# A change to a kernel

A Trainium2 kernel in raw Bass. Each change is traced through the code before it is run; then its result is given, and at the end why.

## The reference

~~~python
import numpy as np
import jax
import jax.numpy as jnp
def _softmax(x, axis=-1):
    return jax.nn.softmax(x, axis=axis)
def _gelu(x):
    return jax.nn.gelu(x, approximate=True)
def _silu(x):
    return jax.nn.silu(x)
def _sigmoid(x):
    return jax.nn.sigmoid(x)
def _layernorm(x, axis=-1, eps=1e-05):
    m = jnp.mean(x, axis=axis, keepdims=True)
    v = jnp.var(x, axis=axis, keepdims=True)
    return (x - m) / jnp.sqrt(v + eps)
def _scatter_add(tgt, idx, src, axis=0):
    return tgt.at[idx].add(src)
def _segment_sum(src, seg, n):
    return jax.ops.segment_sum(src, seg, n)
kernel_name = 'mk_prb_d1_jaxref_r4_4ef713'
def setup_inputs(seed: int=0):
    np.random.seed(seed)
    _w = jnp.asarray
    def _L0_attn_setup():
        import jax, jax.numpy as jnp
        import numpy as np
        H = 1024
        D = H // 4
        key = jax.random.key(seed)
        k1, k2, k3, k4, k5 = jax.random.split(key, 5)
        x = jax.random.normal(k1, (4, 1024, H), dtype=jnp.float32)
        s_in = 1.0 / np.sqrt(H)
        Wqkv = jax.random.normal(k2, (H, 3 * D), dtype=jnp.float32) * s_in
        bqkv = jax.random.normal(k3, (3 * D,), dtype=jnp.float32) * 0.01
        Wo = jax.random.normal(k4, (D, H), dtype=jnp.float32) * (1.0 / np.sqrt(D))
        bo = jax.random.normal(k5, (H,), dtype=jnp.float32) * 0.01
        return {'x': x, 'Wqkv': Wqkv, 'bqkv': bqkv, 'Wo': Wo, 'bo': bo}
    _L0_attn_in = _L0_attn_setup()
    def _L0_ffn_setup():
        import jax, jax.numpy as jnp
        import numpy as np
        HIDDEN = 1024
        INTER = 2752
        def _ternary_quantize(w):
            scale = jnp.mean(jnp.abs(w))
            return jnp.clip(jnp.round(w / scale), -1.0, 1.0) * scale
        key = jax.random.key(seed)
        kx, kg, ku, kd = jax.random.split(key, 4)
        x = jax.random.normal(kx, (2, 512, HIDDEN), dtype=jnp.float32)
        w_gate = _ternary_quantize(jax.random.normal(kg, (INTER, HIDDEN), dtype=jnp.float32) * 0.02)
        w_up = _ternary_quantize(jax.random.normal(ku, (INTER, HIDDEN), dtype=jnp.float32) * 0.02)
        w_down = _ternary_quantize(jax.random.normal(kd, (HIDDEN, INTER), dtype=jnp.float32) * 0.02)
        return {'x': x, 'w_gate': w_gate, 'w_up': w_up, 'w_down': w_down}
    _L0_ffn_in = _L0_ffn_setup()
    _d = {'L0_attn_x': _L0_attn_in['x'], 'L0_attn_Wqkv': _L0_attn_in['Wqkv'], 'L0_attn_bqkv': _L0_attn_in['bqkv'], 'L0_attn_Wo': _L0_attn_in['Wo'], 'L0_attn_bo': _L0_attn_in['bo'], 'L0_ffn_w_gate': _L0_ffn_in['w_gate'], 'L0_ffn_w_up': _L0_ffn_in['w_up'], 'L0_ffn_w_down': _L0_ffn_in['w_down']}
    _x0 = _d['L0_attn_x']
    _d['L0_attn_x'] = jax.random.normal(jax.random.fold_in(jax.random.key(seed), 1), (4, 512, 1024), dtype=_x0.dtype)
    del _x0
    return _d
def reference(L0_attn_x, L0_attn_Wqkv, L0_attn_bqkv, L0_attn_Wo, L0_attn_bo, L0_ffn_w_gate, L0_ffn_w_up, L0_ffn_w_down):
    def _L0_attn_ref(x, Wqkv, bqkv, Wo, bo):
        import jax, jax.numpy as jnp
        import numpy as np
        H = 1024
        D = H // 4
        B, S, C = x.shape
        d = C // 4
        qkv = jnp.einsum('bsc,cf->bsf', x, Wqkv) + bqkv
        qkv = qkv.reshape(B, S, 3, d)
        q, k, v = (qkv[:, :, 0], qkv[:, :, 1], qkv[:, :, 2])
        scale = 1.0 / jnp.sqrt(jnp.float32(d)).astype(x.dtype)
        attn = jnp.einsum('bqd,bkd->bqk', q, k) * scale
        attn = jax.nn.softmax(attn, axis=-1)
        out = jnp.einsum('bqk,bkd->bqd', attn, v)
        return jnp.einsum('bqd,dc->bqc', out, Wo) + bo
    def _L0_ffn_ref(x, w_gate, w_up, w_down):
        import jax, jax.numpy as jnp
        import numpy as np
        HIDDEN = 1024
        INTER = 2752
        def _ternary_quantize(w):
            scale = jnp.mean(jnp.abs(w))
            return jnp.clip(jnp.round(w / scale), -1.0, 1.0) * scale
        xf = x.astype(jnp.float32) / 128.0
        gate = jnp.einsum('bsh,ih->bsi', xf, w_gate)
        up = jnp.einsum('bsh,ih->bsi', xf, w_up)
        inter = jax.nn.silu(gate) * up
        inter_q = jnp.trunc(jnp.clip(inter * 128.0, -128.0, 127.0)).astype(jnp.int8)
        down = jnp.einsum('bsi,hi->bsh', inter_q.astype(jnp.float32), w_down)
        out = jnp.trunc(jnp.clip(down * 128.0, -128.0, 127.0)).astype(jnp.int8)
        return out
    x = L0_attn_x
    xn = _layernorm(x, axis=-1)
    x = x + _L0_attn_ref(xn, L0_attn_Wqkv, L0_attn_bqkv, L0_attn_Wo, L0_attn_bo) + _L0_ffn_ref(xn, L0_ffn_w_gate, L0_ffn_w_up, L0_ffn_w_down)
    return x
_drawn_inputs = setup_inputs
def setup_inputs(seed=0):
    import zlib
    import numpy as np
    out = dict(_drawn_inputs(seed))
    spreads = {}
    factors = {'L0_attn_bqkv': 5.074, 'L0_attn_bo': 5.771}
    for name, (base, spread) in spreads.items():
        noise = np.random.default_rng([zlib.crc32(name.encode()), seed]).standard_normal(out[name].shape)
        drawn = base * np.exp(spread * noise) if base else spread * noise
        out[name] = jnp.asarray(drawn.astype(out[name].dtype))
    for name, factor in factors.items():
        out[name] = (out[name] * factor).astype(out[name].dtype)
    return out
~~~

## The kernel

This version passes the check below. Parts that the changes do not touch are left out, as marked.

~~~python
from contextlib import ExitStack
import concourse.bass as bass
from concourse import mybir
ALU = mybir.AluOpType
ACT = mybir.ActivationFunctionType
F32 = mybir.dt.float32
F16 = mybir.dt.float16
AX_X = mybir.AxisListType.X
ABSMAX = bass.bass_isa.ReduceOp.absmax
P = 128
W_UNIT = 8192.0
X_UNIT = 1024.0
ROUND = 2.0 ** 23
TINY = 1e-30
EPS = 1e-5
ACT_Q = 128.0
def build(nc, x_tok, x_feat, w_qkv, b_qk, b_v, w_gu, w_gu_last, w_down, w_o, b_o, out):
    TOK, H = x_tok.shape
    KT = H // P
    CH = 512
    B = TOK // CH
    TT = CH // P
    NF = w_qkv.shape[1]
    DT = NF // 3
    D = DT * P
    NI = w_gu.shape[0]
    HALF = P // 2
    IT = NI + 1
    HT = H // P
    SOFT = float(D) ** -0.5
    GU = KT * P
    DN = IT * P
    with ExitStack() as ctx:
        def sb(name, shape, dt):
            return ctx.enter_context(nc.sbuf_tensor(name, shape, dt))
        def sem(name):
            return ctx.enter_context(nc.semaphore(name))
        xn = sb("xn", [P, B, 2, KT, CH], F16)
        act_q = sb("act_q", [P, IT, TOK], F16)
        attn_t = sb("attn_t", [P, DT, TOK], F32)
        gu_in = sb("gu_in", [P, 2, GU], F32)
        gu_hi = sb("gu_hi", [P, 2, 2, KT, P], F16)
        gu_lo = sb("gu_lo", [P, 2, 2, KT, P], F16)
        sig = sb("sig", [P, 2, CH], F32)
        mag = sb("mag", [P, 2, CH], F32)
        sgn = sb("sgn", [P, 2, CH], F16)
        rnd = sb("rnd", [P, CH], F32)
        tmp = sb("tmp", [P, CH], F32)
# ... lines 49 to 57 left out
        to_unit_n = sb("to_unit_n", [P, 2, 2], F32)
        unit = sb("unit", [P, 2, 2], F32)
        descale = sb("descale", [P, 2, 2], F32)
        stats = sb("stats", [P, TT, 2, 6], F32)
        mean_var = sb("mean_var", [P, TT, 2], F32)
        std = sb("std", [P, TT], F32)
        rstd = sb("rstd", [P, TT], F32)
# ... lines 65 to 73 left out
        def in_a(n):
            place[0] += n
            assert place[0] <= IT * TOK // 2
            return a32[:, place[0] - n:place[0]]
# ... lines 78 to 87 left out
        def in_xn(b):
            return xn[:, b, :, :, :].rearrange("p a k s -> p (a k s)")
        dn_in = in_xn(0).bitcast(F32)[:, 0:DN]
        wo_in = in_xn(0).bitcast(F32)[:, DN:DN + 2 * DT * P].rearrange("p (b d c) -> p b d c", b=2, d=DT)
        dn_hi = [in_xn(1 + i)[:, 0:DN].rearrange("p (i c) -> p i c", i=IT) for i in range(2)]
        dn_lo = [in_xn(1 + i)[:, DN:2 * DN].rearrange("p (i c) -> p i c", i=IT) for i in range(2)]
# ... lines 94 to 96 left out
        ps = ctx.enter_context(nc.psum_tensor("ps", [P, 8, CH], F32))
# ... lines 98 to 101 left out
        wo_in_ok = [sem(f"wo_in_ok{i}") for i in range(2)]
        xf_in_ok = [sem(f"xf_in_ok{i}") for i in range(2)]
        stored = [sem(f"stored{i}") for i in range(2)]
        wmax_ok, gmax_ok, wtop_ok, winv_ok, scales_ok = (
            sem("wmax_ok"), sem("gmax_ok"), sem("wtop_ok"), sem("winv_ok"), sem("scales_ok"))
        whi_ok, werr_ok, wlo_ok = sem("whi_ok"), sem("werr_ok"), sem("wlo_ok")
        stats_ok, mv_ok, std_ok, rstd_ok, rstd_x_ok, norm_ok = (
            sem("stats_ok"), sem("mv_ok"), sem("std_ok"), sem("rstd_ok"), sem("rstd_x_ok"), sem("norm_ok"))
        xt_ready, xhi_ok, xlo_ok = sem("xt_ready"), sem("xhi_ok"), sem("xlo_ok")
        qk_ready, qk_ok, v_ready, v_ok = sem("qk_ready"), sem("qk_ok"), sem("v_ready"), sem("v_ok")
        s_ready, max_ok, bias_ok, exp_ok = sem("s_ready"), sem("max_ok"), sem("bias_ok"), sem("exp_ok")
        inv_ok, prob_ok, pt_ready, pt_ok = sem("inv_ok"), sem("prob_ok"), sem("pt_ready"), sem("pt_ok")
        pv_ready, attn_ok = sem("pv_ready"), sem("attn_ok")
        gu_ready, silu_ok, inter_ok, mag_ok, sgn_ok = (
            sem("gu_ready"), sem("silu_ok"), sem("inter_ok"), sem("mag_ok"), sem("sgn_ok"))
        rnd_ok, over_ok, floor_ok, signed_ok, q_ok = (
            sem("rnd_ok"), sem("over_ok"), sem("floor_ok"), sem("signed_ok"), sem("q_ok"))
        dn_ready, res_ok, out_ok, bo_ok = sem("dn_ready"), sem("res_ok"), sem("out_ok"), sem("bo_ok")
        JOBS_B = IT * B
        QKV_B = 1
        DN_B = 1 + IT
        def parts(blk):
            return 2 * blk + (NF - 2)
        block = ctx.enter_context(nc.Block())
        @block.sync
        def _(sp):
            def load_x(b):
                for half in range(2):
                    sp.dma_start(x_in[:, 2 * half:2 * half + 2, :],
                                 x_tok[bass.ds(b * CH + half * 2 * P, 2 * P), :].rearrange("(t p) h -> p t h", p=P)
                                 ).then_inc(x_in_ok[half], 16)
            load_x(0)
            sp.dma_start(wqkv_in, w_qkv.rearrange("p f n -> p (f n)")).then_inc(wqkv_in_ok, 16)
            sp.dma_start(bqk[:, :], b_qk).then_inc(small_in, 16)
            sp.dma_start(bo[:, :], b_o).then_inc(small_in, 16)
            sp.dma_start(bv, b_v.partition_broadcast(P)).then_inc(small_in, 16)
            sp.dma_start(gu_in[:, :, :], w_gu[0]).then_inc(gu_in_ok, 16)
            with sp.Fori(1, B) as b:
                sp.wait_ge(xt_ready, b * TT)
                load_x(b)
            with sp.Fori(1, NI) as t:
                sp.wait_ge(wlo_ok, parts(t + QKV_B))
                sp.dma_start(gu_in[:, :, :], w_gu[bass.ds(t, 1)].rearrange("a p g n -> p (a g) n")).then_inc(gu_in_ok, 16)
            sp.wait_ge(wlo_ok, parts(NI + QKV_B))
            sp.dma_start(gu_in[:, 0, :], w_gu_last).then_inc(gu_in_ok, 16)
            sp.wait_ge(gu_ready, NI * B + 1)
            sp.dma_start(dn_in, w_down[0]).then_inc(dn_in_ok, 16)
            sp.dma_start(wo_in[:, 0, :, :], w_o[0]).then_inc(wo_in_ok[0], 16)
            sp.wait_ge(gu_ready, NI * B + B)
            sp.dma_start(xf_in[0], x_feat[0]).then_inc(xf_in_ok[0], 16)
            def load_down(h, par):
                sp.wait_ge(wlo_ok, parts(h + DN_B))
                sp.dma_start(dn_in, w_down[bass.ds(h, 1)].rearrange("a p n -> p (a n)")).then_inc(dn_in_ok, 16)
                sp.dma_start(wo_in[:, par, :, :],
                             w_o[bass.ds(h, 1)].rearrange("a p d c -> p (a d) c")).then_inc(wo_in_ok[par], 16)
                sp.dma_start(xf_in[par], x_feat[bass.ds(h, 1)].rearrange("a p n -> p (a n)")).then_inc(xf_in_ok[par], 16)
            def store(h, par):
                for c in range(B):
                    sp.wait_ge(out_ok, B * h + (c + 1))
                    sp.dma_start(out[bass.ds(h, 1)].rearrange("a p n -> p (a n)")[:, c * CH:(c + 1) * CH],
                                 out_sb[par][:, c * CH:(c + 1) * CH]).then_inc(stored[par], 16)
            load_down(1, 1)
            store(0, 0)
            with sp.Fori(0, (HT - 1 - 1) // 2) as pair:
                h = pair * 2 + 1
                load_down(h + 1, 0)
                store(h, 1)
                load_down(h + 2, 1)
                store(h + 1, 0)
            store(HT - 1, 1)
            for par in range(2):
                sp.wait_ge(stored[par], 16 * B * HT // 2)
        @block.gpsimd
        def _(pool):
            nc.gpsimd.memset(ident[:, :], 0.0).then_inc(ident0, 1)
            nc.gpsimd.memset(eps[:, :], EPS).then_inc(eps_ok, 1)
            pool.wait_ge(ident0, 1)
            nc.gpsimd.affine_select(out=ident[:, :], in_=ident[:, :], compare_op=ALU.not_equal, fill=1.0,
                                    base=0, pattern=[[-1, P]], channel_multiplier=1).then_inc(ident_ok, 1)
            for n in range(1 + IT + HT):
                pool.wait_ge(wmax_ok, n + 1)
                nc.gpsimd.partition_all_reduce(gmax[:, :], wmax[:, :], P, ABSMAX).then_inc(gmax_ok, 1)
        @block.tensor
        def _(pe):
            def xpart(b, part, k, lo, n):
                if isinstance(b, int):
                    return xn[:, b, part, k, lo:lo + n]
                return xn[:, bass.ds(b, 1), part, k, lo:lo + n].rearrange("p a s -> p (a s)")
            def transposes(b, after=True):
                for t in range(TT):
                    pe.wait_ge(norm_ok, b * TT + (t + 1))
                    if t >= 2:
                        pe.wait_ge(xhi_ok, b * TT + (t - 1))
                        pe.wait_ge(xlo_ok, b * TT + (t - 1))
                    for k in range(KT):
                        mm = nc.tensor.transpose(ps[:, 2 * (t % 2) + k // 4, (k % 4) * P:(k % 4 + 1) * P],
                                                 x_in[:, t, k * P:(k + 1) * P], ident[:, :])
                    mm.then_inc(xt_ready, 1)
# ... lines 200 to 223 left out
            def scores(b):
                pe.wait_ge(qk_ok, b * 4 + 4)
                for t in range(TT):
                    for d in range(DT):
                        mm = nc.tensor.matmul(ps[:, 4 + t, :], q_t[:, d, t * P:(t + 1) * P], k_t[:, d, :],
                                              start=(d == 0), stop=(d == DT - 1))
                    mm.then_inc(s_ready, 1)
            def attend(b):
                for t in range(TT):
                    pe.wait_ge(prob_ok, b * TT + (t + 1))
                    for j in range(TT):
                        mm = nc.tensor.transpose(ps[:, 4 + t, j * P:(j + 1) * P],
                                                 prob[:, t, j * P:(j + 1) * P], ident[:, :])
                    mm.then_inc(pt_ready, 1)
                pe.wait_ge(pt_ok, b * TT + TT)
                pe.wait_ge(v_ok, b * TT + TT)
                for d in range(DT):
                    for j in range(TT):
                        mm = nc.tensor.matmul(ps[:, d, :], v[:, j, d * P:(d + 1) * P], prob_t[:, j, :],
                                              start=(j == 0), stop=(j == TT - 1))
                    mm.then_inc(pv_ready, 1)
            pe.wait_ge(ident_ok, 1)
            transposes(0)
            pe.wait_ge(wlo_ok, NF)
            queries_keys(0)
            pe.wait_ge(qk_ok, 4)
            values(0)
            with pe.Fori(0, B - 1) as b:
                scores(b)
                pe.wait_ge(v_ok, b * TT + TT)
                transposes(b + 1)
                queries_keys(b + 1)
                pe.wait_ge(qk_ok, b * 4 + 8)
                attend(b)
                values(b + 1)
                pe.wait_ge(attn_ok, b * DT + DT)
            scores(B - 1)
            attend(B - 1)
            def gate_up(t, par, first=False):
                pe.wait_ge(wlo_ok, parts(t + (QKV_B + 1)))
                for c in range(B):
                    if not first:
                        pe.wait_ge(inter_ok, B * t + (c + 1 - B))
                    for g in range(2):
                        for k in range(KT):
                            nc.tensor.matmul(ps[:, 2 * c + g, :], gu_hi[:, par, g, k, :], xn[:, c, 0, k, :],
                                             start=(k == 0), stop=False)
                            nc.tensor.matmul(ps[:, 2 * c + g, :], gu_hi[:, par, g, k, :], xn[:, c, 1, k, :],
                                             start=False, stop=False)
                            mm = nc.tensor.matmul(ps[:, 2 * c + g, :], gu_lo[:, par, g, k, :], xn[:, c, 0, k, :],
                                                  start=False, stop=(k == KT - 1))
                    mm.then_inc(gu_ready, 1)
            pe.wait_ge(attn_ok, B * DT)
            gate_up(0, 0, first=True)
            with pe.Fori(0, (NI - 1) // 2) as pair:
                t = pair * 2 + 1
                gate_up(t, 1)
                gate_up(t + 1, 0)
            pe.wait_ge(wlo_ok, parts(IT + QKV_B))
            for c in range(B):
                pe.wait_ge(inter_ok, B * NI + (c + 1 - B))
                for k in range(KT):
                    nc.tensor.matmul(ps[:, 2 * c, :], gu_hi[:, 1, 0, k, :], xn[:, c, 0, k, :],
                                     start=(k == 0), stop=False)
                    nc.tensor.matmul(ps[:, 2 * c, :], gu_hi[:, 1, 0, k, :], xn[:, c, 1, k, :],
                                     start=False, stop=False)
                    mm = nc.tensor.matmul(ps[:, 2 * c, :], gu_lo[:, 1, 0, k, :], xn[:, c, 0, k, :],
                                          start=False, stop=(k == KT - 1))
                mm.then_inc(gu_ready, 1)
            def down(h, par, first=False):
                pe.wait_ge(wlo_ok, parts(h + (DN_B + 1)))
                for c in range(B):
                    if first:
                        pe.wait_ge(inter_ok, B * NI + (c + 1))
                    else:
                        pe.wait_ge(res_ok, B * h + (c + 1 - B))
                        pe.wait_ge(sgn_ok, B * h + (JOBS_B + c + 1 - B))
                    if first:
                        pe.wait_ge(q_ok, B * NI + (c + 1))
                    for i in range(IT):
                        n = P if i < NI else HALF
                        nc.tensor.matmul(ps[:, 2 * c, :], dn_hi[par][0:n, i, :], act_q[0:n, i, c * CH:(c + 1) * CH],
                                         start=(i == 0), stop=False)
                        nc.tensor.matmul(ps[:, 2 * c, :], dn_lo[par][0:n, i, :], act_q[0:n, i, c * CH:(c + 1) * CH],
                                         start=False, stop=(i == IT - 1))
                    if c == 0:
                        pe.wait_ge(wo_in_ok[par], wo_count[0])
                    for d in range(DT):
                        mm = nc.tensor.matmul(ps[:, 2 * c + 1, :], wo_in[:, par, d, :],
                                              attn_t[:, d, c * CH:(c + 1) * CH],
                                              start=(d == 0), stop=(d == DT - 1))
                    mm.then_inc(dn_ready, 1)
            wo_count = [16]
            down(0, 0, first=True)
            with pe.Fori(0, (HT - 1 - 1) // 2) as pair:
                h = pair * 2 + 1
                wo_count[0] = 8 * h + 8
                down(h, 1)
                wo_count[0] = 8 * h + 24
                down(h + 1, 0)
            wo_count[0] = 16 * HT // 2
            down(HT - 1, 1)
        @block.vector
        def _(dve):
            def block_max(blk, src, loaded, count):
                dve.wait_ge(loaded, count)
                nc.vector.tensor_reduce(wmax[:, :], src, AX_X, ALU.max, apply_absolute_value=True).then_inc(wmax_ok, 1)
            def block_scales(blk, par, one, to_value0, to_value1):
                dve.wait_ge(gmax_ok, blk + 1)
# ... lines 333 to 347 left out
            def part_error(done, hi, scale, w):
                dve.wait_ge(whi_ok, done)
                nc.vector.scalar_tensor_tensor(w, hi, scale, w, ALU.mult, ALU.subtract).then_inc(werr_ok, 1)
            GU_VALUE = 1.0 / (W_UNIT * X_UNIT * ACT_Q)
            DN_VALUE = ACT_Q / W_UNIT
            def gu_errors(t, par):
                for g in range(2):
                    part_error(parts(t + QKV_B) + (g + 1),
                               gu_hi[:, par, g, :, :].rearrange("p k c -> p (k c)"),
                               unit[:, par, g:g + 1], gu_in[:, g, :])
            def gu_last_views(g):
                return (gu_hi[:, 1, 0, :, g * HALF:(g + 1) * HALF],
                        gu_in[:, 0, g * GU // 2:(g + 1) * GU // 2].rearrange("p (k c) -> p k c", k=KT))
# ... lines 361 to 380 left out
            def x_low(b):
                for t in range(TT):
                    dve.wait_ge(xhi_ok, b * TT + (t + 1))
                    src = ps[:, 2 * (t % 2):2 * (t % 2) + 2, :].rearrange("p a (k s) -> p (a k) s", s=P)
                    dst = xn[:, bass.ds(b, 1), :, :, t * P:(t + 1) * P].rearrange("p a l k s -> p (a l) k s")
                    nc.vector.tensor_tensor(dst[:, 1], src, dst[:, 0], ALU.subtract).then_inc(xlo_ok, 1)
# ... lines 387 to 427 left out
            def quantise(j, buf, dst):
                n = dst.shape[0]
                dve.wait_ge(mag_ok, j + 1)
                nc.vector.tensor_scalar(rnd[0:n], mag[0:n, buf, :], ROUND, None, ALU.add).then_inc(rnd_ok, 1)
                dve.wait_ge(rnd_ok, j + 1)
                nc.vector.scalar_tensor_tensor(tmp[0:n], rnd[0:n], ROUND, mag[0:n, buf, :],
                                               ALU.subtract, ALU.is_gt).then_inc(over_ok, 1)
                dve.wait_ge(over_ok, j + 1)
                nc.vector.scalar_tensor_tensor(rnd[0:n], rnd[0:n], ROUND, tmp[0:n],
                                               ALU.subtract, ALU.subtract).then_inc(floor_ok, 1)
                dve.wait_ge(floor_ok, j + 1)
                dve.wait_ge(sgn_ok, j + 1)
                nc.vector.tensor_tensor(tmp[0:n], rnd[0:n], sgn[0:n, buf, :], ALU.mult).then_inc(signed_ok, 1)
                dve.wait_ge(signed_ok, j + 1)
                nc.vector.tensor_scalar(dst, tmp[0:n], 127.0, -128.0, ALU.min, ALU.max).then_inc(q_ok, 1)
            def job_b(t, par, c):
                buf = c % 2
                j = B * t + c
                dve.wait_ge(silu_ok, j + 1)
                nc.vector.scalar_tensor_tensor(sig[:, buf, :], ps[:, 2 * c + 1, :], descale[:, par, 1:2],
                                               sig[:, buf, :], ALU.mult, ALU.mult).then_inc(inter_ok, 1)
                dst = act_q[:, bass.ds(t, 1), c * CH:(c + 1) * CH].rearrange("p a s -> p (a s)")
                quantise(j, buf, dst)
            def tile_b(t, par, last=False):
                if not last:
                    block_max(t + (QKV_B + 1), gu_in[:, :, :], gu_in_ok, 16 * t + 32)
                job_b(t, par, 0)
                block_scales(t + (QKV_B + 1), 1 - par, False, GU_VALUE, GU_VALUE * ACT_Q)
                gu_errors(t + 1, 1 - par)
                for c in range(1, B):
                    job_b(t, par, c)
# ... lines 459 to 472 left out
            def dn_max(h, count):
                block_max(h + DN_B, dn_in.rearrange("p (g n) -> p g n", g=2), dn_in_ok, count)
# ... lines 475 to 480 left out
            for c in range(B):
# ... lines 482 to 486 left out
                if c == 0:
                    dn_max(0, 16)
                    block_scales(DN_B, 0, True, DN_VALUE, DN_VALUE)
                    dve.wait_ge(gu_ready, B * NI + 2)
                if c == 1:
                    dn_errors(0, 0)
            def job_c(h, par, c):
                buf = c % 2
                j = B * h + (JOBS_B + c)
                res = out_sb[par][:, c * CH:(c + 1) * CH]
                dve.wait_ge(dn_ready, B * h + (c + 1))
                nc.vector.scalar_tensor_tensor(res, ps[:, 2 * c + 1, :], bo_now[:, par:par + 1],
                                               xf_in[par][:, c * CH:(c + 1) * CH], ALU.add, ALU.add).then_inc(res_ok, 1)
                quantise(j, buf, tmp[:, :])
                dve.wait_ge(q_ok, j + 1)
                dve.wait_ge(res_ok, B * h + (c + 1))
                nc.vector.tensor_tensor(res, res, tmp[:, :], ALU.add).then_inc(out_ok, 1)
            def tile_c(h, par, loads, first=False, last=False):
                if not first:
                    pass
                nc.vector.tensor_copy(bo_now[:, par:par + 1], bo[:, bass.ds(h, 1)]).then_inc(bo_ok, 1)
                dve.wait_ge(bo_ok, h + 1)
                dve.wait_ge(xf_in_ok[par], loads)
                if not last:
                    dn_max(h + 1, 16 * h + 32)
                if first is False:
                    dve.wait_ge(stored[par], store_count[0])
                job_c(h, par, 0)
                if not last:
                    block_scales(h + (DN_B + 1), 1 - par, True, DN_VALUE, DN_VALUE)
                    dn_errors(h + 1, 1 - par)
                for c in range(1, B):
                    job_c(h, par, c)
# ... lines 520 to 531 left out
        def _(act):
            def std_devs(b):
                act.wait_ge(mv_ok, b + 1)
                nc.scalar.activation(std[:, :], mean_var[:, :, 1], ACT.Sqrt, bias=eps[:, 0:1]).then_inc(std_ok, 1)
            def x_high(b):
                for t in range(TT):
                    act.wait_ge(xt_ready, b * TT + (t + 1))
                    src = ps[:, 2 * (t % 2):2 * (t % 2) + 2, :].rearrange("p a (k s) -> p (a k) s", s=P)
                    dst = xn[:, bass.ds(b, 1), :, :, t * P:(t + 1) * P].rearrange("p a l k s -> p (a l) k s")
                    nc.scalar.activation(dst[:, 0], src, ACT.Copy).then_inc(xhi_ok, 1)
            def high(w, scale, hi):
                nc.scalar.activation(hi, w, ACT.Copy, scale=scale).then_inc(whi_ok, 1)
            def low(done, err, scale, lo):
                act.wait_ge(werr_ok, done)
                nc.scalar.activation(lo, err, ACT.Copy, scale=scale).then_inc(wlo_ok, 1)
            def flat(a, n):
                return a.rearrange("p k c -> p (k c)")
            def copy_qk(b):
                for f in range(2 * DT):
                    act.wait_ge(qk_ready, b * 4 + (f + 1))
                    dst = (q_t if f < DT else k_t)[:, f % DT, :]
                    g = f // (NF // 2)
                    nc.scalar.activation(dst, ps[:, f, :], ACT.Identity, bias=bqk[:, f:f + 1],
                                         scale=descale[:, 1, g:g + 1]).then_inc(qk_ok, 1)
            def exps(b):
                act.wait_ge(bias_ok, b + 1)
                for t in range(TT):
                    nc.scalar.activation(prob[:, t, :], ps[:, 4 + t, :], ACT.Exp, bias=soft_bias[:, t:t + 1],
                                         scale=SOFT, accum_out=row_sum[:, t:t + 1]).then_inc(exp_ok, 1)
            def copy_prob_t(b):
                for t in range(TT):
                    act.wait_ge(pt_ready, b * TT + (t + 1))
                    nc.scalar.activation(prob_t[:, :, t * P:(t + 1) * P],
                                         ps[:, 4 + t, :].rearrange("p (j s) -> p j s", s=P),
                                         ACT.Copy).then_inc(pt_ok, 1)
            def copy_attn(b):
                for d in range(DT):
                    act.wait_ge(pv_ready, b * DT + (d + 1))
                    nc.scalar.activation(attn_t[:, d, bass.ds(b * CH, CH)], ps[:, d, :], ACT.Copy).then_inc(attn_ok, 1)
            def gu_high(t, par):
                act.wait_ge(scales_ok, t + (QKV_B + 1))
                for g in range(2):
                    high(gu_in[:, g, :], to_unit[:, par, g:g + 1], flat(gu_hi[:, par, g, :, :], 0))
            def gu_low(t, par):
                for g in range(2):
                    low(parts(t + QKV_B) + (g + 1), gu_in[:, g, :], to_unit_n[:, par, g:g + 1],
                        flat(gu_lo[:, par, g, :, :], 0))
            act.wait_ge(eps_ok, 1)
            std_devs(0)
            x_high(0)
            act.wait_ge(scales_ok, 1)
            for f in range(NF):
                g = f // (NF // 2)
# ... lines 585 to 599 left out
            copy_prob_t(B - 1)
            gu_low(0, 0)
            copy_attn(B - 1)
            def magnitude_sign(j, buf, n, src, scale):
                nonfirst = not (isinstance(j, int) and j < 2)
                if nonfirst:
                    act.wait_ge(over_ok, j - 1)
                nc.scalar.activation(mag[0:n, buf, :], src, ACT.Abs, scale=scale).then_inc(mag_ok, 1)
                if nonfirst:
                    act.wait_ge(signed_ok, j - 1)
                nc.scalar.activation(sgn[0:n, buf, :], src, ACT.Sign, scale=scale).then_inc(sgn_ok, 1)
            def job_b(t, par, c):
                buf, j = c % 2, B * t + c
                act.wait_ge(gu_ready, j + 1)
                nc.scalar.activation(sig[:, buf, :], ps[:, 2 * c, :], ACT.Silu,
                                     scale=descale[:, par, 0:1]).then_inc(silu_ok, 1)
                act.wait_ge(inter_ok, j + 1)
                magnitude_sign(j, buf, P, sig[:, buf, :], 1.0)
            def tile_b(t, par):
                job_b(t, par, 0)
                gu_high(t + 1, 1 - par)
                gu_low(t + 1, 1 - par)
                for c in range(1, B):
                    job_b(t, par, c)
# ... lines 624 to 630 left out
            def last_views(g, parts_of):
                return (gu_in[:, 0, g * GU // 2:(g + 1) * GU // 2].rearrange("p (k c) -> p k c", k=KT),
                        parts_of[:, 1, 0, :, g * HALF:(g + 1) * HALF])
            act.wait_ge(scales_ok, NI + QKV_B + 1)
            for g in range(2):
                w, hi = last_views(g, gu_hi)
                high(w, to_unit[:, 1, g:g + 1], hi)
            for g in range(2):
                w, lo = last_views(g, gu_lo)
                low(parts(NI + QKV_B) + (g + 1), w, to_unit_n[:, 1, g:g + 1], lo)
            for c in range(1, B):
                job_b(NI - 1, 0, c)
            def dn_views(par, g, dst):
                n = DN // 2
                return (dn_in[:, g * n:(g + 1) * n], dst[par].rearrange("p i c -> p (i c)")[:, g * n:(g + 1) * n])
            def dn_high(h, par):
                act.wait_ge(scales_ok, h + (DN_B + 1))
                for g in range(2):
                    w, hi = dn_views(par, g, dn_hi)
                    high(w, to_unit[:, par, 0:1], hi)
            def dn_low(h, par):
                for g in range(2):
                    w, lo = dn_views(par, g, dn_lo)
                    low(parts(h + DN_B) + (g + 1), w, to_unit_n[:, par, 0:1], lo)
            for c in range(B):
                buf, j = c % 2, B * NI + c
                act.wait_ge(gu_ready, j + 1)
                nc.scalar.activation(sig[0:HALF, buf, :], ps[0:HALF, 2 * c, :], ACT.Silu,
                                     scale=descale[0:HALF, 1, 0:1])
                act.wait_ge(over_ok, j - 1)
                nc.scalar.activation(mag[0:HALF, buf, :], ps[HALF:P, 2 * c, :], ACT.Copy,
                                     scale=descale[HALF:P, 1, 1:2]).then_inc(silu_ok, 1)
                act.wait_ge(inter_ok, j + 1)
                magnitude_sign(j, buf, HALF, sig[0:HALF, buf, :], 1.0)
                if c == 1:
                    dn_high(0, 0)
                if c == 2:
                    dn_low(0, 0)
            def job_c(h, par, c):
                buf = c % 2
                j = B * h + (JOBS_B + c)
                act.wait_ge(dn_ready, B * h + (c + 1))
                magnitude_sign(j, buf, P, ps[:, 2 * c, :], descale[:, par, 0:1])
            def tile_c(h, par, last=False):
                job_c(h, par, 0)
                if not last:
                    dn_high(h + 1, 1 - par)
                    dn_low(h + 1, 1 - par)
                for c in range(1, B):
                    job_c(h, par, c)
# ... lines 681 to 686 left out
def kernel(L0_attn_x, L0_attn_Wqkv, L0_attn_bqkv, L0_attn_Wo, L0_attn_bo, L0_ffn_w_gate, L0_ffn_w_up, L0_ffn_w_down):
# ... lines 688 to 699 left out
    def tiles(w, n):
        return w.reshape(-1, n, kt, P).transpose(0, 3, 2, 1)
    gate, up, down = (np.asarray(w) for w in (L0_ffn_w_gate, L0_ffn_w_up, L0_ffn_w_down))
# ... lines 703 to 722 left out
    args = [nc.dram_tensor(k, a.shape, mybir.dt.from_np(a.dtype), kind="ExternalInput").ap() for k, a in arrays.items()]
    out = nc.dram_tensor("out", (kt, P, batch * seq), F32, kind="ExternalOutput").ap()
# ... lines 725 to 728 left out
~~~

## The check

Each version is built for the chip and then run in the instruction-level simulator with its race detector on. The run must end, and the outputs must be finite and agree with the reference within bounds. A version can fail by a data race, a semaphore race, a deadlock, NaN or inf, wrong values, a read of memory that it has not written, or a refusal by the build. The simulator fills memory that was never written with NaN and refuses most reads of bytes that still belong to an earlier tile.

## Change 1, to the kernel above

~~~diff
--- before.py
+++ after.py
@@ -5,12 +5,17 @@
 ACT = mybir.ActivationFunctionType
 F32 = mybir.dt.float32
 F16 = mybir.dt.float16
+I32 = mybir.dt.int32
 AX_X = mybir.AxisListType.X
 ABSMAX = bass.bass_isa.ReduceOp.absmax
 P = 128
 W_UNIT = 8192.0
 X_UNIT = 1024.0
-ROUND = 2.0 ** 23
+HALVES = 2.0 ** 22
+HALVES_UP = HALVES - 0.25
+HALVES_DOWN = HALVES - 0.75
+ONES = 2.0 ** 23
+ONES_DOWN = 2.0 ** 23 + 1
 TINY = 1e-30
 EPS = 1e-5
 ACT_Q = 128.0
@@ -58,6 +63,9 @@
         to_unit_n = sb("to_unit_n", [P, 2, 2], F32)
         unit = sb("unit", [P, 2, 2], F32)
         descale = sb("descale", [P, 2, 2], F32)
+        lo_sum = sb("lo_sum", [P, 2, 2], F32)
+        lo_top = sb("lo_top", [P, 2], F32)
+        has_lo = sb("has_lo", [P, 2], F32)
         stats = sb("stats", [P, TT, 2, 6], F32)
         mean_var = sb("mean_var", [P, TT, 2], F32)
         std = sb("std", [P, TT], F32)
@@ -105,6 +113,7 @@
         wmax_ok, gmax_ok, wtop_ok, winv_ok, scales_ok = (
             sem("wmax_ok"), sem("gmax_ok"), sem("wtop_ok"), sem("winv_ok"), sem("scales_ok"))
         whi_ok, werr_ok, wlo_ok = sem("whi_ok"), sem("werr_ok"), sem("wlo_ok")
+        lo_sum_ok, lo_top_ok, has_lo_ok = sem("lo_sum_ok"), sem("lo_top_ok"), sem("has_lo_ok")
         stats_ok, mv_ok, std_ok, rstd_ok, rstd_x_ok, norm_ok = (
             sem("stats_ok"), sem("mv_ok"), sem("std_ok"), sem("rstd_ok"), sem("rstd_x_ok"), sem("norm_ok"))
         xt_ready, xhi_ok, xlo_ok = sem("xt_ready"), sem("xhi_ok"), sem("xlo_ok")
@@ -114,8 +123,7 @@
         pv_ready, attn_ok = sem("pv_ready"), sem("attn_ok")
         gu_ready, silu_ok, inter_ok, mag_ok, sgn_ok = (
             sem("gu_ready"), sem("silu_ok"), sem("inter_ok"), sem("mag_ok"), sem("sgn_ok"))
-        rnd_ok, over_ok, floor_ok, signed_ok, q_ok = (
-            sem("rnd_ok"), sem("over_ok"), sem("floor_ok"), sem("signed_ok"), sem("q_ok"))
+        rnd_ok, floor_ok, signed_ok, q_ok = sem("rnd_ok"), sem("floor_ok"), sem("signed_ok"), sem("q_ok")
         dn_ready, res_ok, out_ok, bo_ok = sem("dn_ready"), sem("res_ok"), sem("out_ok"), sem("bo_ok")
         JOBS_B = IT * B
         QKV_B = 1
@@ -140,9 +148,9 @@
                 sp.wait_ge(xt_ready, b * TT)
                 load_x(b)
             with sp.Fori(1, NI) as t:
-                sp.wait_ge(wlo_ok, parts(t + QKV_B))
+                sp.wait_ge(lo_sum_ok, 2 * t)
                 sp.dma_start(gu_in[:, :, :], w_gu[bass.ds(t, 1)].rearrange("a p g n -> p (a g) n")).then_inc(gu_in_ok, 16)
-            sp.wait_ge(wlo_ok, parts(NI + QKV_B))
+            sp.wait_ge(lo_sum_ok, 2 * NI)
             sp.dma_start(gu_in[:, 0, :], w_gu_last).then_inc(gu_in_ok, 16)
             sp.wait_ge(gu_ready, NI * B + 1)
             sp.dma_start(dn_in, w_down[0]).then_inc(dn_in_ok, 16)
@@ -150,7 +158,7 @@
             sp.wait_ge(gu_ready, NI * B + B)
             sp.dma_start(xf_in[0], x_feat[0]).then_inc(xf_in_ok[0], 16)
             def load_down(h, par):
-                sp.wait_ge(wlo_ok, parts(h + DN_B))
+                sp.wait_ge(lo_sum_ok, 2 * h + 2 * IT)
                 sp.dma_start(dn_in, w_down[bass.ds(h, 1)].rearrange("a p n -> p (a n)")).then_inc(dn_in_ok, 16)
                 sp.dma_start(wo_in[:, par, :, :],
                              w_o[bass.ds(h, 1)].rearrange("a p d c -> p (a d) c")).then_inc(wo_in_ok[par], 16)
@@ -181,6 +189,13 @@
             for n in range(1 + IT + HT):
                 pool.wait_ge(wmax_ok, n + 1)
                 nc.gpsimd.partition_all_reduce(gmax[:, :], wmax[:, :], P, ABSMAX).then_inc(gmax_ok, 1)
+                if n >= QKV_B:
+                    m, par = n - QKV_B, (n - QKV_B) % 2
+                    pool.wait_ge(lo_sum_ok, 2 * m + 2)
+                    nc.gpsimd.partition_all_reduce(lo_top[:, :], lo_sum[:, par, :], P, ABSMAX).then_inc(lo_top_ok, 1)
+                    pool.wait_ge(lo_top_ok, m + 1)
+                    nc.gpsimd.tensor_tensor(has_lo[:, par:par + 1], lo_top[:, 0:1], lo_top[:, 1:2],
+                                            ALU.add).then_inc(has_lo_ok, 1)
         @block.tensor
         def _(pe):
             def xpart(b, part, k, lo, n):
@@ -242,6 +257,7 @@
                         mm = nc.tensor.matmul(ps[:, d, :], v[:, j, d * P:(d + 1) * P], prob_t[:, j, :],
                                               start=(j == 0), stop=(j == TT - 1))
                     mm.then_inc(pv_ready, 1)
+            low_reg = pe.alloc_register("low_parts")
             pe.wait_ge(ident_ok, 1)
             transposes(0)
             pe.wait_ge(wlo_ok, NF)
@@ -259,70 +275,79 @@
                 pe.wait_ge(attn_ok, b * DT + DT)
             scores(B - 1)
             attend(B - 1)
+            def parts_made(n):
+                pe.wait_ge(wlo_ok, parts(n + (QKV_B + 1)))
+                pe.wait_ge(has_lo_ok, n + 1)
+            def by_low_parts(par, body):
+                pe.reg_load(low_reg, has_lo[0:1, par:par + 1].bitcast(I32))
+                with pe.If_ne(low_reg, 0):
+                    body(True)
+                with pe.Else():
+                    body(False)
+            def gate_up_job(dst, par, g, c, low, following=None):
+                for k in range(KT):
+                    nc.tensor.matmul(dst, gu_hi[:, par, g, k, :], xn[:, c, 0, k, :], start=(k == 0), stop=False)
+                    if low:
+                        nc.tensor.matmul(dst, gu_lo[:, par, g, k, :], xn[:, c, 0, k, :], start=False, stop=False)
+                    if k == KT - 1 and following is not None:
+                        parts_made(following)
+                    mm = nc.tensor.matmul(dst, gu_hi[:, par, g, k, :], xn[:, c, 1, k, :],
+                                          start=False, stop=(k == KT - 1))
+                return mm
             def gate_up(t, par, first=False):
-                pe.wait_ge(wlo_ok, parts(t + (QKV_B + 1)))
-                for c in range(B):
-                    if not first:
-                        pe.wait_ge(inter_ok, B * t + (c + 1 - B))
-                    for g in range(2):
-                        for k in range(KT):
-                            nc.tensor.matmul(ps[:, 2 * c + g, :], gu_hi[:, par, g, k, :], xn[:, c, 0, k, :],
-                                             start=(k == 0), stop=False)
-                            nc.tensor.matmul(ps[:, 2 * c + g, :], gu_hi[:, par, g, k, :], xn[:, c, 1, k, :],
-                                             start=False, stop=False)
-                            mm = nc.tensor.matmul(ps[:, 2 * c + g, :], gu_lo[:, par, g, k, :], xn[:, c, 0, k, :],
-                                                  start=False, stop=(k == KT - 1))
-                    mm.then_inc(gu_ready, 1)
+                def jobs(low):
+                    for c in range(B):
+                        if not first:
+                            pe.wait_ge(inter_ok, B * t + (c + 1 - B))
+                        gate_up_job(ps[:, 2 * c, :], par, 0, c, low)
+                        gate_up_job(ps[:, 2 * c + 1, :], par, 1, c, low,
+                                    t + 1 if c == B - 1 else None).then_inc(gu_ready, 1)
+                by_low_parts(par, jobs)
             pe.wait_ge(attn_ok, B * DT)
+            parts_made(0)
             gate_up(0, 0, first=True)
             with pe.Fori(0, (NI - 1) // 2) as pair:
                 t = pair * 2 + 1
                 gate_up(t, 1)
                 gate_up(t + 1, 0)
-            pe.wait_ge(wlo_ok, parts(IT + QKV_B))
-            for c in range(B):
-                pe.wait_ge(inter_ok, B * NI + (c + 1 - B))
-                for k in range(KT):
-                    nc.tensor.matmul(ps[:, 2 * c, :], gu_hi[:, 1, 0, k, :], xn[:, c, 0, k, :],
-                                     start=(k == 0), stop=False)
-                    nc.tensor.matmul(ps[:, 2 * c, :], gu_hi[:, 1, 0, k, :], xn[:, c, 1, k, :],
-                                     start=False, stop=False)
-                    mm = nc.tensor.matmul(ps[:, 2 * c, :], gu_lo[:, 1, 0, k, :], xn[:, c, 0, k, :],
-                                          start=False, stop=(k == KT - 1))
-                mm.then_inc(gu_ready, 1)
-            def down(h, par, first=False):
-                pe.wait_ge(wlo_ok, parts(h + (DN_B + 1)))
+            def last_jobs(low):
                 for c in range(B):
-                    if first:
-                        pe.wait_ge(inter_ok, B * NI + (c + 1))
-                    else:
-                        pe.wait_ge(res_ok, B * h + (c + 1 - B))
-                        pe.wait_ge(sgn_ok, B * h + (JOBS_B + c + 1 - B))
-                    if first:
-                        pe.wait_ge(q_ok, B * NI + (c + 1))
-                    for i in range(IT):
-                        n = P if i < NI else HALF
-                        nc.tensor.matmul(ps[:, 2 * c, :], dn_hi[par][0:n, i, :], act_q[0:n, i, c * CH:(c + 1) * CH],
-                                         start=(i == 0), stop=False)
-                        nc.tensor.matmul(ps[:, 2 * c, :], dn_lo[par][0:n, i, :], act_q[0:n, i, c * CH:(c + 1) * CH],
-                                         start=False, stop=(i == IT - 1))
-                    if c == 0:
-                        pe.wait_ge(wo_in_ok[par], wo_count[0])
-                    for d in range(DT):
-                        mm = nc.tensor.matmul(ps[:, 2 * c + 1, :], wo_in[:, par, d, :],
-                                              attn_t[:, d, c * CH:(c + 1) * CH],
-                                              start=(d == 0), stop=(d == DT - 1))
-                    mm.then_inc(dn_ready, 1)
-            wo_count = [16]
-            down(0, 0, first=True)
-            with pe.Fori(0, (HT - 1 - 1) // 2) as pair:
+                    pe.wait_ge(inter_ok, B * NI + (c + 1 - B))
+                    gate_up_job(ps[:, 2 * c, :], 1, 0, c, low,
+                                IT if c == B - 1 else None).then_inc(gu_ready, 1)
+            by_low_parts(1, last_jobs)
+            def down(h, par, wo_loads, first=False, last=False):
+                def jobs(low):
+                    for c in range(B):
+                        dst = ps[:, 2 * c, :]
+                        if first:
+                            pe.wait_ge(q_ok, B * NI + (c + 1))
+                        else:
+                            pe.wait_ge(res_ok, B * h + (c + 1 - B))
+                            pe.wait_ge(sgn_ok, B * h + (JOBS_B + c + 1 - B))
+                        for i in range(IT):
+                            n = P if i < NI else HALF
+                            q = act_q[0:n, i, c * CH:(c + 1) * CH]
+                            nc.tensor.matmul(dst, dn_hi[par][0:n, i, :], q,
+                                             start=(i == 0), stop=(i == IT - 1 and not low))
+                            if low:
+                                nc.tensor.matmul(dst, dn_lo[par][0:n, i, :], q, start=False, stop=(i == IT - 1))
+                        if c == 0:
+                            pe.wait_ge(wo_in_ok[par], wo_loads)
+                        for d in range(DT):
+                            if c == B - 1 and d == DT - 1 and not last:
+                                parts_made(h + (IT + 1))
+                            mm = nc.tensor.matmul(ps[:, 2 * c + 1, :], wo_in[:, par, d, :],
+                                                  attn_t[:, d, c * CH:(c + 1) * CH],
+                                                  start=(d == 0), stop=(d == DT - 1))
+                        mm.then_inc(dn_ready, 1)
+                by_low_parts(par, jobs)
+            down(0, 0, 16, first=True)
+            with pe.Fori(0, (HT - 2) // 2) as pair:
                 h = pair * 2 + 1
-                wo_count[0] = 8 * h + 8
-                down(h, 1)
-                wo_count[0] = 8 * h + 24
-                down(h + 1, 0)
-            wo_count[0] = 16 * HT // 2
-            down(HT - 1, 1)
+                down(h, 1, 16 * pair + 16)
+                down(h + 1, 0, 16 * pair + 32)
+            down(HT - 1, 1, 16 * HT // 2, last=True)
         @block.vector
         def _(dve):
             def block_max(blk, src, loaded, count):
@@ -428,18 +453,17 @@
             def quantise(j, buf, dst):
                 n = dst.shape[0]
                 dve.wait_ge(mag_ok, j + 1)
-                nc.vector.tensor_scalar(rnd[0:n], mag[0:n, buf, :], ROUND, None, ALU.add).then_inc(rnd_ok, 1)
+                nc.vector.tensor_scalar(rnd[0:n], mag[0:n, buf, :], HALVES_UP, HALVES,
+                                        ALU.add, ALU.max).then_inc(rnd_ok, 1)
                 dve.wait_ge(rnd_ok, j + 1)
-                nc.vector.scalar_tensor_tensor(tmp[0:n], rnd[0:n], ROUND, mag[0:n, buf, :],
-                                               ALU.subtract, ALU.is_gt).then_inc(over_ok, 1)
-                dve.wait_ge(over_ok, j + 1)
-                nc.vector.scalar_tensor_tensor(rnd[0:n], rnd[0:n], ROUND, tmp[0:n],
-                                               ALU.subtract, ALU.subtract).then_inc(floor_ok, 1)
+                nc.vector.tensor_scalar(tmp[0:n], rnd[0:n], HALVES_DOWN, ONES,
+                                        ALU.subtract, ALU.add).then_inc(floor_ok, 1)
                 dve.wait_ge(floor_ok, j + 1)
                 dve.wait_ge(sgn_ok, j + 1)
-                nc.vector.tensor_tensor(tmp[0:n], rnd[0:n], sgn[0:n, buf, :], ALU.mult).then_inc(signed_ok, 1)
+                nc.vector.scalar_tensor_tensor(sgn[0:n, buf, :], tmp[0:n], ONES_DOWN, sgn[0:n, buf, :],
+                                               ALU.subtract, ALU.mult).then_inc(signed_ok, 1)
                 dve.wait_ge(signed_ok, j + 1)
-                nc.vector.tensor_scalar(dst, tmp[0:n], 127.0, -128.0, ALU.min, ALU.max).then_inc(q_ok, 1)
+                nc.vector.tensor_scalar(dst, sgn[0:n, buf, :], 127.0, -128.0, ALU.min, ALU.max).then_inc(q_ok, 1)
             def job_b(t, par, c):
                 buf = c % 2
                 j = B * t + c
@@ -497,10 +521,10 @@
                 dve.wait_ge(dn_ready, B * h + (c + 1))
                 nc.vector.scalar_tensor_tensor(res, ps[:, 2 * c + 1, :], bo_now[:, par:par + 1],
                                                xf_in[par][:, c * CH:(c + 1) * CH], ALU.add, ALU.add).then_inc(res_ok, 1)
-                quantise(j, buf, tmp[:, :])
+                quantise(j, buf, sgn[:, buf, :])
                 dve.wait_ge(q_ok, j + 1)
                 dve.wait_ge(res_ok, B * h + (c + 1))
-                nc.vector.tensor_tensor(res, res, tmp[:, :], ALU.add).then_inc(out_ok, 1)
+                nc.vector.tensor_tensor(res, res, sgn[:, buf, :], ALU.add).then_inc(out_ok, 1)
             def tile_c(h, par, loads, first=False, last=False):
                 if not first:
                     pass
@@ -541,9 +565,11 @@
                     nc.scalar.activation(dst[:, 0], src, ACT.Copy).then_inc(xhi_ok, 1)
             def high(w, scale, hi):
                 nc.scalar.activation(hi, w, ACT.Copy, scale=scale).then_inc(whi_ok, 1)
-            def low(done, err, scale, lo):
+            def low(done, err, scale, lo, total=None):
                 act.wait_ge(werr_ok, done)
                 nc.scalar.activation(lo, err, ACT.Copy, scale=scale).then_inc(wlo_ok, 1)
+                if total is not None:
+                    nc.scalar.activation(err, err, ACT.Abs, scale=scale, accum_out=total).then_inc(lo_sum_ok, 1)
             def flat(a, n):
                 return a.rearrange("p k c -> p (k c)")
             def copy_qk(b):
@@ -575,7 +601,7 @@
             def gu_low(t, par):
                 for g in range(2):
                     low(parts(t + QKV_B) + (g + 1), gu_in[:, g, :], to_unit_n[:, par, g:g + 1],
-                        flat(gu_lo[:, par, g, :, :], 0))
+                        flat(gu_lo[:, par, g, :, :], 0), lo_sum[:, par, g:g + 1])
             act.wait_ge(eps_ok, 1)
             std_devs(0)
             x_high(0)
@@ -600,13 +626,13 @@
             copy_prob_t(B - 1)
             gu_low(0, 0)
             copy_attn(B - 1)
-            def magnitude_sign(j, buf, n, src, scale):
+            def magnitude_sign(j, buf, n, src, scale, used, count):
                 nonfirst = not (isinstance(j, int) and j < 2)
                 if nonfirst:
-                    act.wait_ge(over_ok, j - 1)
+                    act.wait_ge(rnd_ok, j - 1)
                 nc.scalar.activation(mag[0:n, buf, :], src, ACT.Abs, scale=scale).then_inc(mag_ok, 1)
                 if nonfirst:
-                    act.wait_ge(signed_ok, j - 1)
+                    act.wait_ge(used, count)
                 nc.scalar.activation(sgn[0:n, buf, :], src, ACT.Sign, scale=scale).then_inc(sgn_ok, 1)
             def job_b(t, par, c):
                 buf, j = c % 2, B * t + c
@@ -614,7 +640,7 @@
                 nc.scalar.activation(sig[:, buf, :], ps[:, 2 * c, :], ACT.Silu,
                                      scale=descale[:, par, 0:1]).then_inc(silu_ok, 1)
                 act.wait_ge(inter_ok, j + 1)
-                magnitude_sign(j, buf, P, sig[:, buf, :], 1.0)
+                magnitude_sign(j, buf, P, sig[:, buf, :], 1.0, q_ok, j - 1)
             def tile_b(t, par):
                 job_b(t, par, 0)
                 gu_high(t + 1, 1 - par)
@@ -637,7 +663,7 @@
                 high(w, to_unit[:, 1, g:g + 1], hi)
             for g in range(2):
                 w, lo = last_views(g, gu_lo)
-                low(parts(NI + QKV_B) + (g + 1), w, to_unit_n[:, 1, g:g + 1], lo)
+                low(parts(NI + QKV_B) + (g + 1), w, to_unit_n[:, 1, g:g + 1], lo, lo_sum[:, 1, g:g + 1])
             for c in range(1, B):
                 job_b(NI - 1, 0, c)
             def dn_views(par, g, dst):
@@ -651,17 +677,17 @@
             def dn_low(h, par):
                 for g in range(2):
                     w, lo = dn_views(par, g, dn_lo)
-                    low(parts(h + DN_B) + (g + 1), w, to_unit_n[:, par, 0:1], lo)
+                    low(parts(h + DN_B) + (g + 1), w, to_unit_n[:, par, 0:1], lo, lo_sum[:, par, g:g + 1])
             for c in range(B):
                 buf, j = c % 2, B * NI + c
                 act.wait_ge(gu_ready, j + 1)
                 nc.scalar.activation(sig[0:HALF, buf, :], ps[0:HALF, 2 * c, :], ACT.Silu,
                                      scale=descale[0:HALF, 1, 0:1])
-                act.wait_ge(over_ok, j - 1)
+                act.wait_ge(rnd_ok, j - 1)
                 nc.scalar.activation(mag[0:HALF, buf, :], ps[HALF:P, 2 * c, :], ACT.Copy,
                                      scale=descale[HALF:P, 1, 1:2]).then_inc(silu_ok, 1)
                 act.wait_ge(inter_ok, j + 1)
-                magnitude_sign(j, buf, HALF, sig[0:HALF, buf, :], 1.0)
+                magnitude_sign(j, buf, HALF, sig[0:HALF, buf, :], 1.0, q_ok, j - 1)
                 if c == 1:
                     dn_high(0, 0)
                 if c == 2:
@@ -670,7 +696,11 @@
                 buf = c % 2
                 j = B * h + (JOBS_B + c)
                 act.wait_ge(dn_ready, B * h + (c + 1))
-                magnitude_sign(j, buf, P, ps[:, 2 * c, :], descale[:, par, 0:1])
+                if isinstance(h, int) and B * h + c < 2:
+                    used, count = q_ok, JOBS_B + c - 1
+                else:
+                    used, count = out_ok, B * h + (c - 1)
+                magnitude_sign(j, buf, P, ps[:, 2 * c, :], descale[:, par, 0:1], used, count)
             def tile_c(h, par, last=False):
                 job_c(h, par, 0)
                 if not last:
~~~

### Trace

1. Hunks in order.
- Constants: `ROUND` goes; `HALVES_UP` = 2^22-0.25, `HALVES_DOWN` = 2^22-0.75, `ONES` = 2^23 and `ONES_DOWN` = 2^23+1 come.
- New SBUF: `lo_sum`, `lo_top`, `has_lo`. New semaphores `lo_sum_ok`, `lo_top_ok`, `has_lo_ok`; `over_ok` is removed.
- SP: reloads of `gu_in` and `dn_in` wait on `lo_sum_ok`.
- Pool: per weight tile, an all-reduce of `lo_sum` and an add into `has_lo`.
- PE: the low-part matmuls sit under a register branch; waits for the next tile's parts move before the last matmul of the current one; `wo_count` becomes an argument.
- DVE: `quantise` is rewritten and holds its result in `sgn` (fp16); `job_c` adds from `sgn`.
- ACT: `low` gains an in-place Abs with `accum_out`; `magnitude_sign` waits on `rnd_ok` and on `q_ok` or `out_ok`.

2. Shapes: H=1024, KT=8, CH=512, B=4, NI=21, IT=22, HT=8, DT=2. `parts(n+2)` = NF+2(n+1), the `wlo_ok` count after weight tile n. Gate tiles are n=0..21, down tiles n=22..29.

3. Does the new floor give trunc? mag=0: 2^22-0.25, max gives 2^22; less HALVES_DOWN is 0.75; plus 2^23 rounds to 2^23+1; less ONES_DOWN is 0. mag=n exactly: n-0.25 ties between n-0.5 and n at spacing 0.5, and even gives n. mag=n+0.5 ties to n. Anything above, below n+1, gives n+0.5. The second step rounds n+0.75 or n+1.25 to n+1, then n is left. All constants are exact in fp32. In fp16, integers up to 2048 are exact, and larger ones are clipped to 127 or -128. The values agree with the reference.

4. Are `rnd`, `tmp`, `mag`, `sgn` protected? `mag` now has one quantise reader, the `rnd_ok` instruction. ACT job j waits `rnd_ok` >= j-1, so job j-2, the last user of that buffer, has read it. `sgn` in job_b: `q_ok` >= j-1 covers job j-2's in-place product and clip. In job_c, `out_ok` >= B*h+c-1 is job B*h+c-2's final add; for h=0, c=0,1 the count is `q_ok` JOBS_B+c-1, the matching gate job. On the half tile, the up value in `mag` is written after `rnd_ok` j-1 and overwritten only after `inter_ok` j+1. These buffers close.

5. SP reload counts. Gate load t waits 2t: tiles 0..t-1 have both sums. Last load: 2*21=42. `load_down(h)`: 2h+44 means tiles through 22+h-1. At h=1 this is 46, both halves of down tile 0. Each sum comes after the low write of its half on ACT, a strict FIFO, so the reload follows both reads of the staging buffer.

6. Is Abs written over `err` right behind a `lo` read of `err` a hazard? Both are ACT instructions over the same bytes with the same pattern, and the later one only writes what it has itself read, in stream order, behind a FIFO predecessor. The `lo` values cannot be affected by this. There is no wait between them; a detector that demanded one for write-after-read on one FIFO engine would complain, which remains a small risk.

7. Pool. Trip n=1: m=0, waits `lo_sum_ok` 2, reduces `lo_sum[:, 0, :]`, waits `lo_top_ok` 1, adds into `has_lo[:,0]`. The wait between the cross-core producer and the add meets the warning in the Trainium skill's "GPSIMD Engine Reference" about Pool instructions and cores. Last n=30: m=29, `lo_sum_ok` 60, and the total is 2*30. Parities: last gate tile m=21 is par 1, as `by_low_parts(1, ...)`; down h=0 is m=22, par 0.
May the next reduce overwrite `lo_top` before the add reads it? It needs `lo_sum_ok` 2m+4, made by ACT after `gu_ready` of tile m job 0, and PE passed `has_lo_ok` m+1 before that tile. Ordered. The same chain protects `lo_sum` and `has_lo` two tiles later.

8. Can Pool's new wait stall `gmax`? gmax for block m+2 now stands behind `lo_sum` of tile m. That sum needs scales of block m+1 only, whose gmax is earlier. At DVE tile t, `block_scales(t+2)` needs tile t's sum, made in ACT tile t-1 (tile 0: `gu_low(0, 0)` before `copy_attn`). No cycle.

9. Do moved PE waits deadlock? Gate tile t's last matmul waits for tile t+1's parts. ACT makes them after job (t,0), before jobs 1..3; DVE does max, job 0, scales, errors likewise. They need only gu_ready 4t+1. For t=20, ACT makes the last tile's parts before `job_b(NI - 1, 0, c)` with c>=1, so DVE's errors must already precede those jobs.
Last gate tile, c=3 waits for tile 22: `dn_in` loads after gu_ready 85, maximum at DVE c==0, dn_high after ACT c==1, dn_low after c==2. None needs gu_ready 88. SP's wait for 88 stands after the `dn_in` and `wo_in` issues.
Down h: parts of h+1 follow job_c(h,0). Its load for h=1→2 waits `store(0,0)`, i.e. out_ok 4, all of tile 0, not tile 1's last matmul. At h=7 `last=True` drops the wait. No cycle appears.

10. Removed waits: first `down` drops `inter_ok` but keeps `q_ok` 84+c+1, which follows mag_ok and so inter_ok. Thus both PSUM banks 2c and 2c+1 have been read. Other `down` trips keep `res_ok` and `sgn_ok`. The half-tile still waits `inter_ok` of the preceding tile.

11. Parts overwritten early? `gu_high(t+1)` runs after gu_ready 4t+1, when tile t-1 matmuls, same parity, are finished. Down h=0 parts lie in `in_xn(1)` and are written after gu_ready 86, when job 1 has read that slice.

12. Matmul flags: gate starts at k=0 and stops at the final hi×xn-low product in both branches. Down without low stops at i=21 on hi; with low on lo. Skipping occurs only when the summed magnitudes have zero bits; Abs and add of zeros give +0, and any nonzero sum takes the full branch. Each branch increments `gu_ready` or `dn_ready` four times. `wo_loads`: h=1:16, h=2:32, h=7:64, each matching that slot's loads.

13. The register load reads `has_lo[0:1, par]` after `has_lo_ok`; both branches of the previous tile contain that wait, and the first uses `parts_made(0)`. Four-byte view, aligned.

14. Space: the printed large tensors are 65536+90112+16384+8192*3+4096*2+2048*3 = 210944 bytes, against about 212,800 usable. The rest is partly left out, so the total cannot be formed; growth is 32 bytes of payload. A small risk stays.

15. `block_scales`, `dn_errors` and the half-tile DVE body are left out; nothing printed conflicts with them.

16. No fault was found. The riskiest new access is PE's read of `has_lo`, closed by `pe.wait_ge(has_lo_ok, n + 1)`; next is the in-place Abs, closed for SP by `sp.wait_ge(lo_sum_ok, 2 * t)`. The version is expected to pass, with residual doubt over the adjacent ACT write-after-read and space.

Verdict before the run: it passes the check (chance of passing: 80 in 100).

### Result

The version passed the check.

## Why change 1 passed

A near version gave wrong values:

~~~text
output 0 (4, 512, 1024): relative error 7.631e+01 (under 2e-2 is asked for); farthest at (3, 358, 838): -127.36239624023438 for 0.6376147270202637
~~~

From that version to this one:

~~~diff
--- before.py
+++ after.py
@@ -12,7 +12,8 @@
 W_UNIT = 8192.0
 X_UNIT = 1024.0
-HALVES_UP = 2.0 ** 22 - 0.25
-HALVES_DOWN = 2.0 ** 22 - 0.75
-ONES_UP = 2.0 ** 23
+HALVES = 2.0 ** 22
+HALVES_UP = HALVES - 0.25
+HALVES_DOWN = HALVES - 0.75
+ONES = 2.0 ** 23
 ONES_DOWN = 2.0 ** 23 + 1
 TINY = 1e-30
@@ -453,12 +454,13 @@
                 n = dst.shape[0]
                 dve.wait_ge(mag_ok, j + 1)
-                nc.vector.tensor_scalar(rnd[0:n], mag[0:n, buf, :], HALVES_UP, HALVES_DOWN,
-                                        ALU.add, ALU.subtract).then_inc(rnd_ok, 1)
+                nc.vector.tensor_scalar(rnd[0:n], mag[0:n, buf, :], HALVES_UP, HALVES,
+                                        ALU.add, ALU.max).then_inc(rnd_ok, 1)
                 dve.wait_ge(rnd_ok, j + 1)
-                nc.vector.tensor_scalar(tmp[0:n], rnd[0:n], ONES_UP, ONES_DOWN,
-                                        ALU.add, ALU.subtract).then_inc(floor_ok, 1)
+                nc.vector.tensor_scalar(tmp[0:n], rnd[0:n], HALVES_DOWN, ONES,
+                                        ALU.subtract, ALU.add).then_inc(floor_ok, 1)
                 dve.wait_ge(floor_ok, j + 1)
                 dve.wait_ge(sgn_ok, j + 1)
-                nc.vector.tensor_tensor(sgn[0:n, buf, :], tmp[0:n], sgn[0:n, buf, :], ALU.mult).then_inc(signed_ok, 1)
+                nc.vector.scalar_tensor_tensor(sgn[0:n, buf, :], tmp[0:n], ONES_DOWN, sgn[0:n, buf, :],
+                                               ALU.subtract, ALU.mult).then_inc(signed_ok, 1)
                 dve.wait_ge(signed_ok, j + 1)
                 nc.vector.tensor_scalar(dst, sgn[0:n, buf, :], 127.0, -128.0, ALU.min, ALU.max).then_inc(q_ok, 1)
~~~

The weak place is the first rounding in `quantise`. Adding `HALVES_UP` = 2^22-0.25 rounds to steps of 0.5 only at or above 2^22; just below, fp32 steps are 0.25. For 0 < mag < 0.125 the sum stays at 2^22-0.25. The near version subtracted `HALVES_DOWN`, got 0.5, added `ONES_UP`, and the tie at 2^23+0.5 went to even, 2^23. Minus `ONES_DOWN` that is -1, where truncation wants 0. At mag = 0 the -1 is hidden, because `sgn` is 0.

Here `HALVES, ALU.add, ALU.max` lifts such sums to 2^22. They become 0.75, then 2^23+1, then 0. As the max takes the second operation slot, `HALVES_DOWN` and `ONES_DOWN` each move one instruction on; both subtractions stay exact.

In the message, -127.36239624023438 lies 128.00001 below 0.6376147270202637, so at that element the FFN term likely came out as -128 instead of 0. The likely path is many tiny gate products stored in `act_q` as 1 of the opposite sign and summed by `down`. The intermediate values were not run. The deciding rule is fp32 rounding applied to the code's constants; the Trainium skill's page "VectorE: DVE Perf Modes" gives FP32 internal compute, and the message shows only the wrong values.

On a chip. No chip run of this version is shown, and a pass in the simulator leaves that open.

The trace in hindsight. The forecast was right. Step 3 decided it: it put mag = 0 through the max, getting 2^22, 0.75, 2^23+1 and 0, and checked the ties at n and n+0.5. It did not single out 0 < mag < 0.125, the range that only the max saves; mag = 0 alone would be harmless without it. Step 10 leans on left-out vector lines for `inter_ok` in the half tile, and step 15 sets such lines aside. The pass settles step 6's doubt for the checker, the in-place Abs behind the read by `lo`, and step 14's doubt that space might run out at build.

To carry over. When a floor is built by adding a large fp32 constant just under a power of two, test small nonzero inputs that leave the sum below that power, where the spacing is finer, and not only zero and the ties.
